# A change to a kernel

A Trainium2 kernel in raw Bass for eight cores. Each change is traced through the code before it is run; then its result is given, and at the end why.

## The inputs

From the reference program:

~~~python
kernel_name = 'mk_seq_postln_d1_jaxref_2048_489fbf'
def setup_inputs(seed: int = 0):
    np.random.seed(seed)
    _w = jnp.asarray
    def _L0_attn_setup():
        import jax, jax.numpy as jnp
        import numpy as np
        B, S, H = (4, 2048, 2048)
        key = jax.random.key(seed)
        k1, k2, k3 = jax.random.split(key, 3)
        xav_qkv = float(np.sqrt(6.0 / (H + 3 * H)))
        xav_out = float(np.sqrt(6.0 / (H + H)))
        return {'hidden_states': jax.random.normal(k1, (B, S, H), dtype=jnp.float32), 'w_qkv': jax.random.uniform(k2, (3 * H, H), minval=-xav_qkv, maxval=xav_qkv, dtype=jnp.float32), 'b_qkv': jnp.zeros((3 * H,), dtype=jnp.float32), 'w_out': jax.random.uniform(k3, (H, H), minval=-xav_out, maxval=xav_out, dtype=jnp.float32), 'b_out': jnp.zeros((H,), dtype=jnp.float32)}
    _L0_attn_in = _L0_attn_setup()
    def _L0_ffn_setup():
        import jax, jax.numpy as jnp
        import numpy as np
        B, S, D, H = (8, 4096, 2048, 5120)
        def ternarize_weight(w):
            abs_mean = jnp.maximum(jnp.mean(jnp.abs(w)), 1e-05)
            thr = 0.7 * abs_mean
            one = jnp.ones((), dtype=w.dtype)
            q = jnp.where(w > thr, one, jnp.where(w < -thr, -one, jnp.zeros((), dtype=w.dtype)))
            return w + jax.lax.stop_gradient(q * abs_mean - w)
        key = jax.random.key(seed)
        k1, k2, k3 = jax.random.split(key, 3)
        x = jax.random.normal(k1, (B, S, D), dtype=jnp.float32)
        w_fc = jax.random.normal(k2, (H, D), dtype=jnp.float32) / np.sqrt(D).astype(np.float32)
        w_proj = jax.random.normal(k3, (D, H), dtype=jnp.float32) / np.sqrt(H).astype(np.float32)
        return {'x': x, 'w_fc': w_fc, 'w_proj': w_proj}
    _L0_ffn_in = _L0_ffn_setup()
    _d = {
        "L0_attn_hidden_states": _L0_attn_in["hidden_states"],
        "L0_attn_w_qkv": _L0_attn_in["w_qkv"],
        "L0_attn_b_qkv": _L0_attn_in["b_qkv"],
        "L0_attn_w_out": _L0_attn_in["w_out"],
        "L0_attn_b_out": _L0_attn_in["b_out"],
        "L0_ffn_w_fc": _L0_ffn_in["w_fc"],
        "L0_ffn_w_proj": _L0_ffn_in["w_proj"],
    }
    _x0 = _d["L0_attn_hidden_states"]
    _d["L0_attn_hidden_states"] = jax.random.normal(jax.random.fold_in(jax.random.key(seed), 1), (8, 2048, 2048), dtype=_x0.dtype)
    del _x0
    return _d
~~~

## The kernel

This version passes the check below. Parts that the changes do not touch are left out, as marked.

~~~python
import contextlib
import numpy as np
import concourse.bass as bass
import concourse.mybir as mybir
from concourse.bass_utils import run_bass_kernel_spmd
# ... lines 6 to 11 stand in the diff
KB = 1024
ENGINES = ("sync", "gpsimd", "scalar", "vector", "tensor")
ENGSEM = {"vector": "sV", "scalar": "sA", "gpsimd": "sG", "tensor": "sP"}
ORDER = (1, 6, 7, 5, 2, 3, 4)
BANK = {1: 0, 2: 0, 6: 1, 5: 1, 3: 1, 7: 2, 4: 2}
# ... lines 17 to 19 left out
TERN_B = {1: 0, 2: 2, 3: 3, 5: 4, 6: 5, 7: 6, 4: 7}
# ... lines 21 to 23 left out
class Prog:
    def __init__(self, nc):
        self.nc = nc
        self.queue = {e: [] for e in ENGINES}
        self.total = {}
    def op(self, eng, fn, waits=(), mark=True):
        tok = None
        waits = list(waits)
        if mark:
            sem = ENGSEM[eng]
            n = self.total.get(sem, 0)
            if eng != "tensor" and n > 1:
                waits.append((sem, n - 1))
            self.total[sem] = n + 1
            tok = (sem, n + 1)
        self.queue[eng].append((fn, [t for t in waits if t is not None],
                                (tok[0], 1) if mark else None))
        return tok
    def dma(self, eng, out, in_, sem, waits=()):
        self.total[sem] = self.total.get(sem, 0) + 16
        self.queue[eng].append((lambda e: e.dma_start(out=out, in_=in_),
                                [t for t in waits if t is not None], (sem, 16)))
        return (sem, self.total[sem])
    def finalize(self):
        nc = self.nc
        handles = {}
        with contextlib.ExitStack() as stack:
            for name in self.total:
                handles[name] = stack.enter_context(nc.semaphore(name))
            with nc.Block() as block:
                def make(eng_name):
                    def run(eng):
                        passed = {}
                        for fn, waits, inc in self.queue[eng_name]:
                            for sem, v in waits:
                                if passed.get(sem, 0) < v:
                                    eng.wait_ge(handles[sem], v)
                                    passed[sem] = v
                            ins = fn(eng)
                            if inc is not None:
                                ins.then_inc(handles[inc[0]], inc[1])
# ... lines 65 to 70 left out
def build_core():
    nc = bass.Bass("TRN2", target_bir_lowering=False)
    def ext(name, shape):
        return nc.dram_tensor(name, shape, F32, kind="ExternalInput").ap()
    xt_in = ext("xt", [2, 8, 128, 2048])
    x_in = ext("x", [2048, 2048])
# ... lines 77 to 81 left out
    bout_in = ext("bout", [128, 2048])
    out_hbm = nc.dram_tensor("out", [2048, 2048], F32, kind="ExternalOutput").ap()
    def scratch(name, shape, dt=BF16):
        return nc.dram_tensor(name, shape, dt).ap()
    xs = scratch("xs", [7, 128, 8192])
    qs = scratch("qs", [2, 7, 128, 8192])
    ks = scratch("ks", [2, 2, 7, 128, 4096])
    vs = scratch("vs", [2, 2, 7, 128, 4096])
    wos = scratch("wos", [2, 7, 128, 8192])
# ... lines 91 to 102 stand in the diff
    def region(name, off, size):
        assert off + size <= AREA, (name, off)
# ... lines 105 to 111 stand in the diff
            if r_off <= off and off + n * size <= r_off + r_size:
                part = ap[:, (off - r_off) // 2:(off - r_off + n * size) // 2]
                return part if dt == BF16 else part.bitcast(dt)
        raise AssertionError((off, n))
# ... lines 116 to 122 left out
    RINV, RS1, NMR1, RS2, NMR2, MV = 0, 16, 32, 48, 64, 80
    CEPS, CABS, CMEAN, CTHR, CNTHR, CS, MCOL = 82, 83, 85, 87, 89, 91, 92
    def col(c, n=1):
        return st[:, c:c + n]
# ... lines 127 to 131 left out
    STG0 = 176 * KB
# ... lines 133 to 143 left out
    pb = [nc.alloc_psum_tensor("pb%d" % i, [128, 512], F32).ap() for i in range(8)]
    P = Prog(nc)
    P.op("gpsimd", lambda e: e.memset(idn, 0.0))
    t_idn = P.op("gpsimd", lambda e: e.affine_select(
        out=idn, in_=idn, compare_op=AL.not_equal, fill=1.0, base=0,
        pattern=[[-1, 128]], channel_multiplier=1), waits=[("sG", P.total["sG"])])
# ... lines 150 to 154 left out
    def stage_take(n=1):
        i = stage_pos[0]
        if n == 2 and i % 2:
            i = (i + 1) % 8
        stage_pos[0] = (i + n) % 8
        free = [t for k in range(i, i + n) for t in stage_free[k]]
        return i, free
    def stage_store(i, n, outs_ins, waits, held=()):
        toks = None
        for out, in_ in outs_ins:
            toks = P.dma("gpsimd", out, in_, "dG%d" % i, waits=waits)
        for k in range(i, i + n):
            stage_free[k] = [toks] + list(held)
        return toks
    def all_stages():
        return [t for free in stage_free for t in free]
    def engines_now():
        return [(x, P.total[x]) for x in ("sV", "sA", "sG")]
    ready = {}
    done = set()
    def stored(key, tok):
        have = ready.setdefault(key, {})
        have[tok[0]] = max(have.get(tok[0], 0), tok[1])
    def when(key):
        assert key in done, key
# ... lines 180 to 192 stand in the diff
            def commit(t):
                stored(key, stage_store(i, 1, store_aps(p, at(raw, 2 * width, BF16)), [t]))
            return vh, vl, free, commit
        return place
    def pieces(src, toks, kind, place, buf, split=False):
        (s11, s12, s21, s22), (t11, t12, t21, t22) = src, toks
        us = 0.69 if buf[0].shape[1] == 512 else 0.43
        def arith(out, a, b, op, waits):
            return P.op("vector", lambda e: e.tensor_tensor(out, a, b, op=op), waits=waits)
# ... lines 202 to 208 stand in the diff
            ap, vh, vl, t, commit = h
            t = P.op("vector", lambda e: e.tensor_tensor(vl, ap, vh, op=AL.subtract), waits=[t])
            commit(t)
            return t
        b1, b3, b2, b4 = buf
# ... lines 214 to 259 left out
        return aps
    def to_a_tokens(dst, kt):
        def aps(p, sl):
# ... lines 263 to 271 stand in the diff
    srcp_pos = [0]
    class Task:
        def __init__(self, keys, src, body, src_wait=None, load_eng="gpsimd"):
# ... lines 275 to 278 left out
        def load(self):
            if self.loaded is None:
                i = srcp_pos[0]
                srcp_pos[0] ^= 1
                waits = list(srcp_free[i])
                if self.src_wait is not None:
                    waits += when(self.src_wait)
                tok = P.dma(self.load_eng, srcp[i], self.src, "d%s%d" % (self.load_eng, i), waits=waits)
# ... lines 287 to 291 left out
    tasks = []
# ... lines 293 to 295 left out
    def task_step():
        t = tasks[0]
        if t.gen is None:
            t.start()
            if len(tasks) > 1 and tasks[1].loaded is None and (
                    tasks[1].src_wait is None or tasks[1].src_wait in done):
                if srcp_free[srcp_pos[0]] is not None:
                    tasks[1].load()
        try:
            return next(t.gen)
        except StopIteration as e:
            srcp_free[t.loaded[0]] = e.value
            tasks.pop(0)
            for k in t.keys:
                done.add(k)
            return 0.0
# ... lines 312 to 319 left out
        while key not in done:
# ... lines 321 to 328 left out
    def prep_task(kind, src, key, store_aps, last, eng="gpsimd"):
# ... lines 330 to 335 left out
    def abs_task(src, c, key):
        def body(i, tok):
            t = P.op("scalar", lambda e: e.activation(
                srcp[i], srcp[i], AF.Abs, accum_out=absacc[:, c:c + 1]), waits=[tok])
# ... lines 340 to 345 left out
    thr_tok = [None, None]
    def tern_stats(w):
# ... lines 348 to 350 left out
        def part2():
            t1 = P.op("tensor", lambda e: e.matmul(
                pb[7][:, 0:1], ones, col(CABS + w), start=True, stop=True),
                waits=[t, t_const] + misc_free[1])
            t2 = P.op("vector", lambda e: e.tensor_scalar(
                col(CMEAN + w), pb[7][:, 0:1], INV_N, EPS, op0=AL.mult, op1=AL.max), waits=[t1])
            misc_free[1] = [t2]
            P.op("vector", lambda e: e.tensor_single_scalar(
                col(CTHR + w), col(CMEAN + w), 0.7, op=AL.mult), waits=[t2])
            t3 = P.op("vector", lambda e: e.tensor_single_scalar(
                col(CNTHR + w), col(CMEAN + w), -0.7, op=AL.mult), waits=[t2])
            thr_tok[w] = t3
            if w == 1:
                t4 = P.op("vector", lambda e: e.tensor_tensor(
                    col(CS), col(CMEAN), col(CMEAN), op=AL.mult), waits=[t2])
                t5 = P.op("vector", lambda e: e.tensor_tensor(
                    col(CS), col(CS), col(CMEAN + 1), op=AL.mult), waits=[t4])
                thr_tok[1] = t5
# ... lines 369 to 387 stand in the diff
                t4 = arith(s2, s1, q11, AL.subtract, [t3])
                t5 = arith(s4, q12, s2, AL.subtract, [t4])
            else:
                t3 = arith(s1, q12, q11, AL.subtract, [t2] + fb)
# ... lines 392 to 399 stand in the diff
    def tern_fc(quad, kg):
        d = fcs[quad][:, :, kg * 512:(kg + 1) * 512]
        return tern_task(0, wfc_in[quad, kg], ("fc", quad), "A",
                         (d[0:4].rearrange("r p c -> p r c"), d[4:8].rearrange("r p c -> p r c")),
                         kg == 3)
    def tern_pr(db, kt):
        d = prs[db][:, :, kt * 512:(kt + 1) * 512]
        return tern_task(1, wpr_in[db, kt], ("pr", db), "B",
                         (d[0:4].rearrange("r p c -> p r c"), d[4:8].rearrange("r p c -> p r c")),
                         kt == 19)
# ... lines 410 to 459 left out
        t2 = P.op("vector", lambda e: e.reciprocal(col(RINV + 8 * qb, 8), pb[6][:, 0:8]), waits=[t])
# ... lines 461 to 481 left out
        toks = []
# ... lines 483 to 494 left out
    bslots16 = {p: B0 + 16 * KB * i for i, p in enumerate(ORDER)}
# ... lines 496 to 498 left out
    bank_ok = {}
# ... lines 500 to 538 left out
        bank_ok[(g, 0)] = [s["c11"]]
    def to_operand(kind, key, place, bias_of=None):
        def run(p, g, tok):
            c = srce[g]
            bias = bias_of(g) if bias_of else None
            cadd(p, g, tok, c, bias)
            if p == 2:
                c11_copy(g, tok, c, bias)
            if p == 4:
                s = state[g]
                toks = [s["c11"], s["c12"], s["c21"], s["c22"]]
                o = (0, 1, 2, 3) if kind == "B" else (0, 2, 1, 3)
                t = run_all(pieces([c[i] for i in o], [toks[i] for i in o], kind,
                                   stage_place(kind, 512, BF16, key, place(g)), sums))
                srce_free[g] = [t, (ENGSEM["scalar"], P.total["sA"])]
        return run
    def to_scores(qb, kt_of, first):
        def run(p, g, tok):
# ... lines 557 to 560 left out
            if p == 4:
# ... lines 562 to 566 left out
                if first and g == 0:
                    m = P.op("vector", lambda e: e.tensor_tensor(
                        rm[qb], a[:, 0:1024], a[:, 1024:2048], op=AL.max), waits=toks + rm_guard)
                else:
                    m = P.op("vector", lambda e: e.tensor_tensor(
                        rm[qb], rm[qb], a[:, 0:1024], op=AL.max), waits=toks + [rm_tok[qb]])
# ... lines 573 to 577 left out
    yt = [[at(SRCP0 + 4 * KB * (2 * g + i), 1024, F32) for i in range(2)] for g in range(2)]
    yt_free = [[[], []], [[], []]]
    bout_t = at(SUM0 + 4 * KB, 1024, F32)
    bout_tok = [None]
    bn_tok = {}
    def stats(rt, chunk, ap, tok):
        bn_tok[rt] = P.op("vector", lambda e: e.bn_stats(
            bn[:, 24 * rt + 6 * chunk:24 * rt + 6 * chunk + 6], ap), waits=[tok])
    def row_scale(rt, rs, nmr):
        t = P.op("vector", lambda e: e.bn_aggr(col(MV, 2), bn[:, 24 * rt:24 * rt + 24]),
                 waits=[bn_tok[rt], mv_free[0]])
        t = P.op("scalar", lambda e: e.activation(
            col(rs + rt), col(MV + 1), AF.Sqrt, bias=col(CEPS)), waits=[t, t_const])
        t = P.op("vector", lambda e: e.reciprocal(col(rs + rt), col(rs + rt)), waits=[t])
        t = P.op("vector", lambda e: e.scalar_tensor_tensor(
            col(nmr + rt), col(MV), -1.0, col(rs + rt), op0=AL.mult, op1=AL.mult), waits=[t])
        mv_free[0] = t
        return t
    mv_free = [None]
# ... lines 597 to 609 stand in the diff
                t = fold(0, 0, pb[3 * g], tok)
                bank_ok[(g, 0)] = [t]
                finish(g, 0, 0, t)
            elif p == 5:
                finish(g, 1, 1, fold(1, 1, c[3], s["c22"]))
            elif p == 3:
                finish(g, 0, 1, fold(0, 1, c[1], s["c12"]))
            elif p == 4:
                t = fold(1, 0, c[2], s["c21"])
                srce_free[g] = [t]
                finish(g, 1, 0, t)
        return run
    def out_step(qb, qh, ob):
        loaded = {}
# ... lines 624 to 638 stand in the diff
            rt = qb * 8 + i * 4 + jt
            stats(rt, 2 * ob + j, yt[g][i][:, 512 * j:512 * (j + 1)], t)
            got[(g, i)] = got.get((g, i), 0) + 1
            if got[(g, i)] == 2:
                r0 = rows_of(qb, i, jt)
                t = P.dma("gpsimd", yraw[r0:r0 + 128, ob * 1024:(ob + 1) * 1024], yt[g][i],
                          "dW%d%d" % (g, i), waits=[t])
                yt_free[g][i] = [t, bn_tok[rt]]
                stored(("y", qb, qh), t)
                if ob == 1:
                    ln1_tok[rt] = row_scale(rt, RS1, NMR1)
# ... lines 650 to 658 stand in the diff
    yin_free = [[], []]
    ycp_free = [[]]
    y1t_queue = []
# ... lines 662 to 664 left out
        for kt in range(8):
            y1t_queue.append(dict(sb=sb, qh=qh, kt=kt, slot=y1t_no[0] % 2))
            y1t_no[0] += 1
    def y1t_load(y):
        sb, qh, kt, i = y["sb"], y["qh"], y["kt"], y["slot"]
        v = yin[i].rearrange("p (r i c) -> p r i c", r=4, i=2)
        for r in range(4):
            r0 = rows_of(sb, r // 2, 2 * qh + r % 2)
            src = yraw[r0:r0 + 128, :].rearrange("p (i c) -> p i c", i=2)[
                :, :, 128 * kt:128 * kt + 128]
            y["tok"] = P.dma("sync", v[:, r], src, "dI%d" % i,
                             waits=(yin_free[i] + when(("y", sb, qh))) if r == 0 else ())
    def y1t_norm(y):
        t = yin[y["slot"]]
        for r in range(4):
            rt = y["sb"] * 8 + (r // 2) * 4 + 2 * y["qh"] + r % 2
            y["ok"] = P.op("scalar", lambda e, r=r, rt=rt: e.activation(
                t[:, 256 * r:256 * (r + 1)], t[:, 256 * r:256 * (r + 1)], AF.Identity,
                bias=col(NMR1 + rt), scale=col(RS1 + rt)), waits=[y["tok"], ln1_tok[rt]])
    def y1t_turn(y):
        sb, qh, kt = y["sb"], y["qh"], y["kt"]
        key = ("y1", sb)
        v = yin[y["slot"]].rearrange("p (r i c) -> p r i c", r=4, i=2)
        pt = None
        for i in range(2):
# ... lines 690 to 693 left out
            cp = P.op("scalar", lambda e, i=i: e.copy(ycp[i], pb[6 + i]),
                      waits=[pt] + ycp_free[0])
# ... lines 696 to 702 left out
        ycp_free[0] = [x, (ENGSEM["scalar"], P.total["sA"])]
        if qh == 1 and kt == 7:
            done.add(key)
    def pump_y1t(n):
        for _ in range(n):
            if y1t_at["norm"]:
                y1t_turn(y1t_at["norm"])
            y1t_at["norm"] = None
            nxt = y1t_queue.pop(0) if y1t_queue else None
            if nxt:
                y1t_load(nxt)
            if y1t_at["load"]:
                y1t_norm(y1t_at["load"])
            y1t_at["norm"], y1t_at["load"] = y1t_at["load"], nxt
    def ensure_any(key):
        while key not in done:
            if y1t_queue or y1t_at["load"] or y1t_at["norm"]:
                pump_y1t(1)
            else:
# ... lines 722 to 728 stand in the diff
            cadd(p, g, tok, c, None)
            def act(i, name):
                s[name] = P.op("vector", lambda e: e.scalar_tensor_tensor(
                    c[i], c[i], 0.0, c[i], op0=AL.max, op1=AL.mult), waits=[s[name]])
            if p == 2:
                c11_copy(g, tok, c, None)
                act(0, "c11")
            elif p == 5:
                act(3, "c22")
            elif p == 3:
                act(1, "c12")
            elif p == 4:
                act(2, "c21")
# ... lines 742 to 830 stand in the diff
    def full_a(slot, g, kt, hl, dt=BF16):
# ... lines 832 to 841 stand in the diff
    for qb in range(2):
        for sb in range(2):
            for qh in range(2):
                last = (sb, qh) == (1, 1)
                def after(qb=qb):
                    done.add(("s", qb))
                    later(1, lambda: max_part1(qb))
                step("full", ("k", sb), lambda p, sb=sb, qh=qh: ks[sb, qh, p - 1], ("q", qb),
                     lambda p, qb=qb: qs[qb, p - 1],
                     to_scores(qb, lambda g, sb=sb, qh=qh: sb * 4 + qh * 2 + g, (sb, qh) == (0, 0)),
                     budget=6.0, after=after if last else None)
    for ob in range(2):
        for sb in range(2):
            for qh in range(2):
                last = (sb, qh) == (1, 1)
                step("full", ("v", sb), lambda p, sb=sb, qh=qh: vs[sb, qh, p - 1], ("wo", ob),
                     lambda p, ob=ob: wos[ob, p - 1],
                     to_operand("B", ("u", ob),
                                lambda g, ob=ob, sb=sb, qh=qh: to_b(us[ob], sb * 4 + qh * 2 + g)),
                     budget=6.0, after=(lambda ob=ob: done.add(("u", ob))) if last else None)
# ... lines 862 to 884 stand in the diff
        return [abs_task(src, c, ("abs", w) if c == 40 * w + 39 else None)
                for src, c in n_abs[40 * w:40 * w + 40]]
    def stats_task(w):
# ... lines 888 to 912 left out
        src = blocks_of(i)
# ... lines 914 to 920 left out
        src = blocks_of(i)
# ... lines 922 to 959 left out
    for kind, x in order[:10]:
        i, tok = raw_next()
# ... lines 962 to 980 left out
    for n in range(2 * len(groups)):
        unit_no[0] = n - 2 * len(groups)
        run_deferred()
        sb, quad, g = groups[n // 2]
# ... lines 985 to 1035 left out
        def add(out, p, b, x, waits):
            if b is None:
                return P.op("vector", lambda e: e.tensor_tensor(out, pb[p - 1], x, op=AL.add),
                            waits=[u[p]] + waits)
            return P.op("vector", lambda e: e.scalar_tensor_tensor(
                out, pb[p - 1], b, x, op0=AL.add, op1=AL.add), waits=[u[p], t_bqkv] + waits)
        t1 = P.op("scalar", lambda e, c=c: e.copy(c[1], pb[0]), waits=[u[1]] + free)
# ... lines 1043 to 1054 left out
        t5 = add(c[1], 5, None, c[2], [t6, t1])
# ... lines 1056 to 1065 left out
        if quad < 4:
            kind, key, aps = "B", ("q", sb), to_b(qs[sb], 2 * kq + g)
        elif quad < 8:
            kind, key, aps = "A", ("k", sb), to_a_tokens(ks[sb], 2 * kq + g)
        else:
            kind, key, aps = "A", ("v", sb), to_a_tokens(vs[sb], 2 * kq + g)
# ... lines 1072 to 1076 left out
            bank_ok[(g, b)] = bank_of_free[3 * g + b + 1]
    misc_free[0] = list(bank_of_free[7])
    srcp_free[:] = raw_free[:2]
    rm_guard[:] = raw_free[2] + [pe_end]
# ... lines 1081 to 1087 stand in the diff
    ring = ring2 = 0
    for u, (i, n) in enumerate(units):
        s = steps[i]
        p = ORDER[n]
        if s["kind"] == "full":
            ring = (ring + ring % 2) % 6
            chunks.append((u, 0, [ring, ring + 1], A0 + 4 * KB * ring, 4096, 0, 3))
            ring = (ring + 2) % 6
        elif s["kind"] == "fc":
# ... lines 1097 to 1106 stand in the diff
    for x in chunks:
        chunk_of.setdefault(x[0], []).append(x)
    next_chunk = [0]
    chunk_tok = {}
    def load_chunks(u):
        while next_chunk[0] < len(chunks):
            cu, c, cells, off, n, part, look = chunks[next_chunk[0]]
            if cu > u + look or any(cell_busy[k] for k in cells):
                return
            i, m = units[cu]
            s = steps[i]
            if s["akey"] not in done:
                if cu > u + 1:
# ... lines 1120 to 1130 stand in the diff
    b_tok = {}
    b_free = {p: [used[(2 * len(groups) - 1, p)]] for p in ORDER}
# ... lines 1133 to 1144 stand in the diff
        p = ORDER[n]
        opens = p in OPENS
        toks = [None, None]
        parts = chunk_of[u]
        for x in parts:
            _, c, cells, off, width, part, _ = x
            for g in range(2):
                bank = 3 * g + BANK[p]
                ops = []
                if s["kind"] == "full":
                    bo = bslots16[p]
                    for kt in range(8):
                        ah, al = full_a(off, g, kt, 0, s["ahi"]), full_a(off, g, kt, 1)
                        bh, bl = full_b(bo, kt, 0, s["bhi"]), full_b(bo, kt, 1)
                        ops += [(ah, bh), (ah, bl), (al, bh)]
# ... lines 1160 to 1174 stand in the diff
                    waits = []
# ... lines 1176 to 1182 stand in the diff
                             waits=waits, mark=end)
                    if end:
                        toks[g] = t
            for k in cells:
# ... lines 1187 to 1195 stand in the diff
        unit_no[0] = u
        run_deferred()
# ... lines 1198 to 1206 stand in the diff
            now = engines_now()
            bout_free[0] = now
            for g in range(2):
# ... lines 1210 to 1253 stand in the diff
_NC_CACHE = []
def kernel(L0_attn_hidden_states, L0_attn_w_qkv, L0_attn_b_qkv, L0_attn_w_out,
           L0_attn_b_out, L0_ffn_w_fc, L0_ffn_w_proj):
# ... lines 1257 to 1286 left out
~~~

## The check

Each version is built for the chip and then run in the instruction-level simulator with its race detector on. The run must end, and the outputs must be finite and agree with the reference within bounds. A version can fail by a data race, a semaphore race, a deadlock, NaN or inf, wrong values, a read of memory that it has not written, or a refusal by the build. The simulator fills memory that was never written with NaN and refuses most reads of bytes that still belong to an earlier tile. The race detector takes semaphore waits and drains, with what follows from them, as order. Queue order serves between TensorE's matmuls and transposes, except in the row-tile case below; on another engine it does not order a compute instruction's write after an earlier compute instruction's read, whatever the distance. It also counts as data races, when nothing orders them, two engines on one PSUM bank and 32-partition quadrant, reads included; two matmuls from different row tiles of one tiling mode into one bank and quadrant; and two Pool instructions in which different Q7 cores both read or both write the same 16 partitions, the cores being counted from each operand's start partition. A wait on an engine's compute instruction covers its earlier compute instructions. Most reads of SBUF or PSUM bytes last written under another tensor's name are refused, padding included.

## Change 1, to the kernel above

~~~diff
--- before.py
+++ after.py
@@ -6,6 +6,7 @@
 F32 = mybir.dt.float32
 BF16 = mybir.dt.bfloat16
 FP16 = mybir.dt.float16
+FP8 = mybir.dt.float8e4
 AL = mybir.AluOpType
 AF = mybir.ActivationFunctionType
 AX = mybir.AxisListType
@@ -91,12 +92,11 @@
     us = scratch("us", [2, 7, 128, 8192])
     es = scratch("es", [2, 2, 7, 128, 4096])
     y1s = scratch("y1s", [2, 7, 128, 8192])
-    fcs = scratch("fcs", [10, 8, 128, 2048])
-    prs = scratch("prs", [2, 8, 128, 10240])
-    hs = scratch("hs", [2, 2, 7, 128, 10240])
+    fcs = scratch("fcs", [10, 8, 128, 2048], FP8)
+    prs = scratch("prs", [2, 8, 128, 10240], FP8)
+    hs = scratch("hs", [2, 4, 7, 128, 5120])
     ss = scratch("ss", [2, 8, 128, 2048], F32)
     yraw = scratch("yraw", [2048, 2048], F32)
-    zraw = scratch("zraw", [2048, 1024], F32)
     AREA = 204 * KB
     base = (nc.sbuf_top - AREA) & ~31
     regions = []
@@ -105,7 +105,7 @@
         ap = nc.alloc_sbuf_tensor_at(name, [128, size // 2], BF16, offset=base + off).ap()
         regions.append((off, size, ap))
     def at(off, n, dt, of=None):
-        size = 4 if dt == F32 else 2
+        size = 4 if dt == F32 else 1 if dt == FP8 else 2
         for r_off, r_size, ap in regions:
             if of is not None and of != r_off:
                 continue
@@ -180,13 +180,13 @@
         return list(ready[key].items())
     sums = [at(SUM0 + 2 * KB * i, 512, F32) for i in range(4)]
     sum_half = [at(SUM0 + KB * i, 256, F32) for i in range(4)]
-    def stage_place(kind, width, hi_dt, key, store_aps):
+    def stage_place(kind, width, hi_dt, key, store_aps, parts=2):
         def place(p):
             i, free = stage_take()
             raw = STG0 + 2 * KB * i
             if kind == "A":
-                vh = at(raw, 1024, hi_dt).rearrange("p (a h c) -> p a h c", a=2, h=2)[:, :, 0, :]
-                vl = at(raw, 1024, BF16).rearrange("p (a h c) -> p a h c", a=2, h=2)[:, :, 1, :]
+                vh = at(raw, 1024, hi_dt).rearrange("p (a h c) -> p a h c", a=parts, h=2)[:, :, 0, :]
+                vl = at(raw, 1024, BF16).rearrange("p (a h c) -> p a h c", a=parts, h=2)[:, :, 1, :]
             else:
                 vh = at(raw, 2 * width, hi_dt)[:, 0:width]
                 vl = at(raw, 2 * width, BF16)[:, width:2 * width]
@@ -202,7 +202,7 @@
         def high(p, ap, waits):
             vh, vl, free, commit = place(p)
             if kind == "A" and len(vh.shape) == 3:
-                ap = ap.rearrange("p (a c) -> p a c", a=2)
+                ap = ap.rearrange("p (a c) -> p a c", a=vh.shape[1])
             t = P.op("scalar", lambda e: e.activation(vh, ap, AF.Copy), waits=waits + free)
             return ap, vh, vl, t, commit
         def low(h):
@@ -263,9 +263,10 @@
             return [(dst[:, p - 1, :, kt * 512:(kt + 1) * 512].rearrange("q p c -> p q c"),
                      sl.rearrange("p (q c) -> p q c", q=2))]
         return aps
-    def to_a_weights(dst, kg):
+    def to_a_rows(dst, kt):
         def aps(p, sl):
-            return [(dst[p - 1, :, kg * 1024:(kg + 1) * 1024], sl)]
+            return [(dst[:, p - 1, :, kt * 256:(kt + 1) * 256].rearrange("j p c -> p j c"),
+                     sl.rearrange("p (j c) -> p j c", j=4))]
         return aps
     srcp = [at(SRCP0 + 8 * KB * i, 2048, F32) for i in range(2)] + [at(RM0 + 4 * KB, 2048, F32)]
     srcp_free = [[], []]
@@ -369,19 +370,19 @@
         later(2, part2)
     def tern_task(w, src, key, kind, dst_q, last):
         def body(i, tok):
-            a, fa = stage_take(2)
-            q = at(STG0 + 2 * KB * a, 2048, BF16)
+            a, fa = stage_take()
+            q = at(STG0 + 2 * KB * a, 2048, FP8)
             t1 = P.op("vector", lambda e: e.tensor_scalar(
-                q, srcp[i], col(CNTHR + w), None, op0=AL.is_lt), waits=[tok, thr_tok[w]] + fa)
+                q, srcp[i], col(CNTHR + w), None, op0=AL.is_lt, saturate=False), waits=[tok, thr_tok[w]] + fa)
             t2 = P.op("vector", lambda e: e.scalar_tensor_tensor(
-                q, srcp[i], col(CTHR + w), q, op0=AL.is_gt, op1=AL.subtract), waits=[t1])
+                q, srcp[i], col(CTHR + w), q, op0=AL.is_gt, op1=AL.subtract, saturate=False), waits=[t1])
             yield 3.6
-            b, fb = stage_take(2)
-            s = at(STG0 + 2 * KB * b, 2048, BF16)
+            b, fb = stage_take()
+            s = at(STG0 + 2 * KB * b, 2048, FP8)
             q11, q12, q21, q22 = [q[:, 512 * k:512 * (k + 1)] for k in range(4)]
             s1, s2, s3, s4 = [s[:, 512 * k:512 * (k + 1)] for k in range(4)]
             def arith(out, x, y, op, waits):
-                return P.op("vector", lambda e: e.tensor_tensor(out, x, y, op=op), waits=waits)
+                return P.op("vector", lambda e: e.tensor_tensor(out, x, y, op=op, saturate=False), waits=waits)
             if kind == "A":
                 t3 = arith(s1, q21, q22, AL.add, [t2] + fb)
                 arith(s3, q11, q21, AL.subtract, [])
@@ -392,8 +393,8 @@
                 arith(s3, q22, q12, AL.subtract, [])
                 t4 = arith(s2, q22, s1, AL.subtract, [t3])
                 t5 = arith(s4, q21, s2, AL.subtract, [t4])
-            stored(key, stage_store(a, 2, [(dst_q[0], q.rearrange("p (r c) -> p r c", r=4))], [t2], [t5]))
-            stored(key, stage_store(b, 2, [(dst_q[1], s.rearrange("p (r c) -> p r c", r=4))], [t5]))
+            stored(key, stage_store(a, 1, [(dst_q[0], q.rearrange("p (r c) -> p r c", r=4))], [t2], [t5]))
+            stored(key, stage_store(b, 1, [(dst_q[1], s.rearrange("p (r c) -> p r c", r=4))], [t5]))
             yield 1.8
             return [t2]
         return Task([key] if last else [], src, body)
@@ -597,13 +598,13 @@
     ln1_tok = {}
     def rows_of(sb, i, jt):
         return sb * 1024 + i * 512 + jt * 128
-    def to_rows(tiles, scale_of, c_waits, finish):
+    def to_rows(tile_of, scale_of, c_waits, finish):
         def run(p, g, tok):
             c = srce[g]
             s = state[g]
             cadd(p, g, tok, c, None)
             def fold(i, j, ap, t):
-                y = (tiles or zt)[g][i][:, 512 * j:512 * (j + 1)]
+                y = tile_of(g, i, j)
                 return P.op("vector", lambda e: e.scalar_tensor_tensor(
                     y, ap, scale_of(g, i), y, op0=AL.mult, op1=AL.add), waits=[t] + c_waits(g, i))
             if p == 2:
@@ -624,15 +625,20 @@
         got = {}
         def begin():
             if qh == 0 and qb == 0:
-                bout_tok[0] = P.dma("sync", bout_t, bout_in[:, ob * 1024:(ob + 1) * 1024], "dC",
+                bout_tok[0] = P.dma("gpsimd", bout_t, bout_in[:, ob * 1024:(ob + 1) * 1024], "dD",
                                     waits=bout_free[0])
             for g in range(2):
                 for i in range(2):
                     r0 = rows_of(qb, i, 2 * qh + g)
-                    t = P.dma("gpsimd", yt[g][i], x_in[r0:r0 + 128, ob * 1024:(ob + 1) * 1024],
-                              "dY%d%d" % (g, i), waits=yt_free[g][i])
-                    loaded[(g, i)] = P.op("gpsimd", lambda e, g=g, i=i: e.tensor_tensor(
-                        yt[g][i], yt[g][i], bout_t, op=AL.add), waits=[t, bout_tok[0]])
+                    loaded[(g, i)] = P.dma("gpsimd", yt[g][i],
+                                           x_in[r0:r0 + 128, ob * 1024:(ob + 1) * 1024],
+                                           "dY%d%d" % (g, i), waits=yt_free[g][i])
+        def begin2():
+            for g in range(2):
+                for i in range(2):
+                    loaded[(g, i)] = P.op("vector", lambda e, g=g, i=i: e.tensor_tensor(
+                        yt[g][i], yt[g][i], bout_t, op=AL.add),
+                        waits=[loaded[(g, i)], bout_tok[0]])
             bout_free[0] = [loaded[(1, 1)]]
         def finish(g, i, j, t):
             jt = 2 * qh + g
@@ -650,9 +656,9 @@
                     if (g, i) == (1, 1):
                         done.add(("y", qb, qh))
                         later(2, lambda: add_y1t(qb, qh))
-        run = to_rows(yt, lambda g, i: col(RINV + qb * 8 + i * 4 + 2 * qh + g),
+        run = to_rows(lambda g, i, j: yt[g][i][:, 512 * j:512 * (j + 1)], lambda g, i: col(RINV + qb * 8 + i * 4 + 2 * qh + g),
                       lambda g, i: [loaded[(g, i)], rinv_tok[qb]], finish)
-        return begin, run
+        return begin, begin2, run
     bout_free = [[]]
     yin = [at(RM0 + 4 * KB * i, 1024, F32) for i in range(2)]
     ycp = [at(RM0 + 8 * KB + 2 * KB * i, 512, F32) for i in range(2)]
@@ -722,7 +728,6 @@
                 assert tasks, key
                 task_step()
     def to_hidden(sb, quad):
-        base_run = None
         def run(p, g, tok):
             c = srce[g]
             s = state[g]
@@ -742,89 +747,60 @@
                 t = run_all(pieces([c[0], c[2], c[1], c[3]],
                                    [s["c11"], s["c21"], s["c12"], s["c22"]], "A", stage_place(
                                        "A", 512, BF16, ("h", sb),
-                                       to_a_tokens(hs[sb], 2 * quad + g)), sums))
+                                       to_a_rows(hs[sb], 2 * quad + g), 4), sums))
                 srce_free[g] = [t, (ENGSEM["scalar"], P.total["sA"])]
         return run
     SRCE2 = 162 * KB
-    zt_off = (178 * KB, 182 * KB, 186 * KB, 190 * KB)
-    zt_free = [[[], []], [[], []]]
-    a2_off = (152 * KB, 194 * KB, 142 * KB)
-    ln2_tok = {}
-    def ffn2_step(sb, qh, db, last):
+    zt_off = [178 * KB + 2 * KB * k for k in range(7)] + [140 * KB]
+    zt_free = [[[] for _ in range(4)] for _ in range(2)]
+    a2_off = (192 * KB, 152 * KB, 142 * KB)
+    def ffn2_step(sb, jt):
         loaded = {}
-        got = {}
+        got = [0, 0]
         def begin():
-            for g in range(2):
-                for i in range(2):
-                    jt = 2 * qh + g
-                    r0 = rows_of(sb, i, jt)
-                    rt = sb * 8 + i * 4 + jt
-                    t = P.dma("gpsimd", zt[g][i], yraw[r0:r0 + 128, db * 1024:(db + 1) * 1024],
-                              "dY%d%d" % (g, i), waits=zt_free[g][i])
-                    loaded[(g, i)] = P.op("scalar", lambda e, g=g, i=i, rt=rt: e.activation(
-                        zt[g][i], zt[g][i], AF.Identity, bias=col(NMR1 + rt), scale=col(RS1 + rt)),
-                        waits=[t, ln1_tok[rt]])
+            for i in range(2):
+                r0 = rows_of(sb, i, jt)
+                for k in range(4):
+                    loaded[(i, k)] = P.dma("gpsimd", zt[i][k], yraw[r0:r0 + 128, 512 * k:512 * (k + 1)],
+                                           "dZ%d%d" % (i, k), waits=zt_free[i][k])
+        def begin2():
+            for i in range(2):
+                rt = sb * 8 + i * 4 + jt
+                for k in range(4):
+                    loaded[(i, k)] = P.op("scalar", lambda e, i=i, k=k, rt=rt: e.activation(
+                        zt[i][k], zt[i][k], AF.Identity, bias=col(NMR1 + rt), scale=col(RS1 + rt)),
+                        waits=[loaded[(i, k)], ln1_tok[rt]])
         def finish(g, i, j, t):
-            jt = 2 * qh + g
             rt = sb * 8 + i * 4 + jt
-            stats(rt, 2 * db + j, zt[g][i][:, 512 * j:512 * (j + 1)], t)
-            got[(g, i)] = got.get((g, i), 0) + 1
-            if got[(g, i)] < 2:
+            stats(rt, 2 * g + j, zt[i][2 * g + j], t)
+            got[i] += 1
+            if got[i] < 4:
                 return
             r0 = rows_of(sb, i, jt)
-            if db == 0:
-                t = P.dma("gpsimd", zraw[r0:r0 + 128, :], zt[g][i], "dW%d%d" % (g, i), waits=[t])
-                zt_free[g][i] = [t, bn_tok[rt]]
-                stored(("z", rt), t)
-                done.add(("z", rt))
-                return
             n = row_scale(rt, RS2, NMR2)
-            def apply(ap, waits):
-                return P.op("scalar", lambda e: e.activation(
-                    ap, ap, AF.Identity, bias=col(NMR2 + rt), scale=col(RS2 + rt)), waits=waits)
-            a = apply(zt[g][i], [n])
-            t = P.dma("gpsimd", out_hbm[r0:r0 + 128, 1024:2048], zt[g][i], "dW%d%d" % (g, i),
-                      waits=[a])
-            if last:
-                z, zl = early[(g, i)]
-            else:
-                z = zt[g][i]
-                zl = P.dma("gpsimd", z, zraw[r0:r0 + 128, :], "dY%d%d" % (g, i),
-                           waits=[t] + when(("z", rt)))
-            a = apply(z, [zl, n])
-            t = P.dma("gpsimd", out_hbm[r0:r0 + 128, 0:1024], z, "dO%d%d" % (g, i), waits=[a])
-            zt_free[g][i] = [t]
-        early = {}
-        def load_early(tok):
-            for g in range(2):
-                for i in range(2):
-                    jt = 2 * qh + g
-                    rt = sb * 8 + i * 4 + jt
-                    r0 = rows_of(sb, i, jt)
-                    z = early_z[2 * g + i]
-                    zl = P.dma("sync", z, zraw[r0:r0 + 128, :], "dZ%d%d" % (g, i),
-                               waits=[tok] + when(("z", rt)))
-                    early[(g, i)] = (z, zl)
-        rows = to_rows(None, lambda g, i: col(CS), lambda g, i: [loaded[(g, i)], thr_tok[1]], finish)
-        def run(p, g, tok):
-            rows(p, g, tok)
-            if last and p == 1 and g == 1:
-                load_early(tok)
-        return begin, run
+            for k in range(4):
+                a = P.op("scalar", lambda e, i=i, k=k, rt=rt: e.activation(
+                    zt[i][k], zt[i][k], AF.Identity, bias=col(NMR2 + rt), scale=col(RS2 + rt)),
+                    waits=[n])
+                t = P.dma("gpsimd", out_hbm[r0:r0 + 128, 512 * k:512 * (k + 1)], zt[i][k],
+                          "dO%d%d" % (i, k), waits=[a])
+                zt_free[i][k] = [t]
+        run = to_rows(lambda g, i, j: zt[i][2 * g + j], lambda g, i: col(CS),
+                      lambda g, i: [loaded[(i, 2 * g)], loaded[(i, 2 * g + 1)], thr_tok[1]], finish)
+        return begin, begin2, run
     main_regions = list(regions)
     regions.clear()
-    for k in range(7):
-        region("bw%d" % k, 20 * KB * k, 20 * KB)
+    for k in range(14):
+        region("bw%d" % k, 10 * KB * k, 10 * KB)
     for k in range(3):
         region("aw%d" % k, a2_off[k], 10 * KB)
     for g in range(2):
         region("cw%d" % g, SRCE2 + 8 * KB * g, 8 * KB)
-        for i in range(2):
-            region("z%d%d" % (g, i), zt_off[2 * g + i], 4 * KB)
+    for k in range(8):
+        region("z%d" % k, zt_off[k], 2 * KB)
     srce2 = [[at(SRCE2 + 8 * KB * g + 2 * KB * k, 512, F32) for k in range(4)] for g in range(2)]
-    zt = [[at(zt_off[2 * g + i], 1024, F32) for i in range(2)] for g in range(2)]
-    early_z = [at(4 * KB * k, 1024, F32) for k in range(4)]
-    b2 = {p: at(20 * KB * i, 10240, BF16) for i, p in enumerate(ORDER)}
+    zt = [[at(zt_off[4 * i + k], 512, F32) for k in range(4)] for i in range(2)]
+    b2 = {(p, d): at(10 * KB * (2 * i + d), 10240, FP8) for i, p in enumerate(ORDER) for d in range(2)}
     a2 = [at(a2_off[k], 5120, BF16) for k in range(3)]
     regions[:] = main_regions
     steps = []
@@ -832,10 +808,10 @@
         return at(slot, 4096, dt)[:, kt * 512 + hl * 256 + g * 128:kt * 512 + hl * 256 + g * 128 + 128]
     def full_b(slot, kt, hl, dt=BF16):
         return at(slot, 8192, dt)[:, kt * 1024 + hl * 512:kt * 1024 + hl * 512 + 512]
-    def step(kind, akey, asrc, bkey, bsrc, run, begin=None, budget=0.0, y1t=0, ahi=BF16, bhi=BF16,
-             after=None):
+    def step(kind, akey, asrc, bkey, bsrc, run, begin=None, begin2=None, budget=0.0, y1t=0,
+             ahi=BF16, bhi=BF16, after=None):
         steps.append(dict(kind=kind, akey=akey, asrc=asrc, bkey=bkey, bsrc=bsrc, run=run,
-                          begin=begin, budget=budget, y1t=y1t, ahi=ahi, bhi=bhi, after=after))
+                          begin=begin, begin2=begin2, budget=budget, y1t=y1t, ahi=ahi, bhi=bhi, after=after))
     def bias_cols(quad):
         return lambda g: (bqkv[:, 4 * quad + g:4 * quad + g + 1],
                           bqkv[:, 4 * quad + 2 + g:4 * quad + 2 + g + 1])
@@ -862,23 +838,21 @@
     for ob in range(2):
         for qb in range(2):
             for qh in range(2):
-                begin, run = out_step(qb, qh, ob)
+                begin, begin2, run = out_step(qb, qh, ob)
                 step("full", ("e", qb), lambda p, qb=qb, qh=qh: es[qb, qh, p - 1], ("u", ob),
-                     lambda p, ob=ob: us[ob, p - 1], run, begin=begin, budget=0.0,
-                     y1t=1 if ob else 0, ahi=FP16)
+                     lambda p, ob=ob: us[ob, p - 1], run, begin=begin, begin2=begin2,
+                     budget=0.0, y1t=1 if ob else 0, ahi=FP16)
     for sb in range(2):
         for quad in range(10):
             step("fc", ("fc", quad), lambda p, quad=quad: fcs[quad, TERN_A[p]], ("y1", sb),
-                 lambda p, sb=sb: y1s[sb, p - 1], to_hidden(sb, quad), y1t=(quad % 2 + 1) if sb == 0 else 0,
+                 lambda p, sb=sb: y1s[sb, p - 1], to_hidden(sb, quad), budget=2.0, y1t=0.5 if sb == 0 else 0,
                  bhi=FP16,
                  after=(lambda sb=sb: done.add(("h", sb))) if quad == 9 else None)
-    for db in range(2):
-        for sb in range(2):
-            for qh in range(2):
-                last = (db, sb, qh) == (1, 1, 1)
-                begin, run = ffn2_step(sb, qh, db, last)
-                step("pr", ("h", sb), lambda p, sb=sb, qh=qh: hs[sb, qh, p - 1], ("pr", db),
-                     lambda p, db=db: prs[db, TERN_B[p]], run, begin=begin)
+    for sb in range(2):
+        for jt in range(4):
+            begin, begin2, run = ffn2_step(sb, jt)
+            step("pr", ("h", sb), lambda p, sb=sb, jt=jt: hs[sb, jt, p - 1], ("pr", 1),
+                 lambda p: None, run, begin=begin, begin2=begin2)
     n_abs = [(wfc_in[q, k], 4 * q + k) for q in range(10) for k in range(4)] + \
         [(wpr_in[d, k], 40 + 20 * d + k) for d in range(2) for k in range(20)]
     def abs_group(w):
@@ -1081,7 +1055,6 @@
     racc_free[0] = raw_free[2] + [pe_end]
     tasks.extend(t for t, _ in background)
     tasks.extend([tern_fc(q, k) for q in range(10) for k in range(4)])
-    tasks.extend([tern_pr(d, k) for d in range(2) for k in range(20)])
     units = [(i, n) for i in range(len(steps)) for n in range(7)]
     cell_free = [[pe_end] for _ in range(6)]
     chunks = []
@@ -1097,10 +1070,9 @@
             chunks.append((u, 0, [ring], A0 + 4 * KB * ring, 2048, 0, 6))
             ring = (ring + 1) % 6
         else:
-            for c in range(2):
-                k = 6 + ring2 % 3
-                ring2 += 1
-                chunks.append((u, c, [k], k - 6, 5120, c, 2))
+            k = 6 + ring2 % 3
+            ring2 += 1
+            chunks.append((u, 0, [k], k - 6, 5120, 0, 2))
     cell_free += [[] for _ in range(3)]
     cell_busy = [False] * 8 + [True]
     chunk_of = {}
@@ -1120,11 +1092,10 @@
                     return
                 ensure_any(s["akey"])
             src = s["asrc"](ORDER[m])
-            if s["kind"] == "pr":
-                src = src[:, 5120 * part:5120 * (part + 1)]
             waits = [t for k in cells for t in cell_free[k]] + when(s["akey"])
-            chunk_tok[(cu, c)] = P.dma("sync", a2[off] if s["kind"] == "pr" else at(off, n, BF16), src, "dA%d" % cells[0],
-                                       waits=waits)
+            chunk_tok[(cu, c)] = P.dma(
+                "sync", a2[off] if s["kind"] == "pr" else at(off, n, FP8 if s["kind"] == "fc" else BF16),
+                src, "dA%d" % cells[0], waits=waits)
             for k in cells:
                 cell_busy[k] = True
             next_chunk[0] += 1
@@ -1133,12 +1104,12 @@
     def load_b(i, p):
         s = steps[i]
         ensure_any(s["bkey"])
-        if s["kind"] == "pr":
-            dst = b2[p]
-        else:
-            dst = at(bslots16[p], 8192, BF16)
-        b_tok[p] = P.dma("sync", dst, s["bsrc"](p), "dB%d" % p,
+        b_tok[p] = P.dma("sync", at(bslots16[p], 8192, BF16), s["bsrc"](p), "dB%d" % p,
                          waits=b_free.get(p, []) + when(s["bkey"]))
+    def load_b2(k, waits):
+        p, d = ORDER[k // 2], k % 2
+        b_tok[(p, d)] = P.dma("sync", b2[(p, d)], prs[d, TERN_B[p]], "dP%d" % k,
+                              waits=waits + when(("pr", d)))
     def product(u):
         i, n = units[u]
         s = steps[i]
@@ -1160,15 +1131,14 @@
                 elif s["kind"] == "fc":
                     bo = bslots16[p]
                     for kt in range(8):
-                        a = at(off, 2048, BF16)[:, kt * 256 + g * 128:kt * 256 + g * 128 + 128]
+                        a = at(off, 2048, FP8)[:, kt * 256 + g * 128:kt * 256 + g * 128 + 128]
                         ops += [(a, full_b(bo, kt, 0, s["bhi"])), (a, full_b(bo, kt, 1))]
                 else:
-                    for kt in range(10):
-                        b = b2[p][:, (10 * part + kt) * 512:(10 * part + kt + 1) * 512]
-                        a = a2[off]
+                    for kt in range(20):
+                        b = b2[(p, g)][:, kt * 512:(kt + 1) * 512]
                         for hl in range(2):
-                            o = kt * 512 + hl * 256 + g * 128
-                            ops.append((a[:, o:o + 128], b))
+                            o = kt * 256 + hl * 128
+                            ops.append((a2[off][:, o:o + 128], b))
                 for k, (lhs, rhs) in enumerate(ops):
                     first = k == 0 and c == 0
                     end = k == len(ops) - 1
@@ -1176,7 +1146,8 @@
                     if k == 0:
                         waits = [chunk_tok[(u, c)]]
                         if c == 0:
-                            waits += [b_tok[p]] + bank_ok.get((g, BANK[p]), [])
+                            waits += [b_tok[(p, g) if s["kind"] == "pr" else p]]
+                            waits += bank_ok.get((g, BANK[p]), [])
                     t = P.op("tensor", lambda e, lhs=lhs, rhs=rhs, bank=bank,
                              go=(first and opens), end=(end and x is parts[-1]): e.matmul(
                                  pb[bank], lhs, rhs, start=go, stop=end, skip_group_check=True),
@@ -1187,9 +1158,11 @@
                 cell_free[k] = [toks[1]]
                 cell_busy[k] = False
         return p, toks
-    for p in ORDER:
+    y1t_due = [0.0]
+    load_b(0, ORDER[0])
+    load_chunks(0)
+    for p in ORDER[1:]:
         load_b(0, p)
-    load_chunks(0)
     for u in range(len(units)):
         i, n = units[u]
         s = steps[i]
@@ -1198,9 +1171,15 @@
         if s["kind"] == "pr" and n == 0 and steps[i - 1]["kind"] == "fc":
             for g in range(2):
                 srce[g] = srce2[g]
+        if n == 0 and s["kind"] == "fc" and steps[i - 1]["kind"] == "full":
+            for g in range(2):
+                srcp_free[g] = yt_free[g][0] + yt_free[g][1]
+            tasks.extend([tern_pr(d, k) for d in range(2) for k in range(20)])
         if n == 0 and s["kind"] == "fc" and steps[i + 1]["kind"] == "pr":
-            cell_free[6] = [t for a in yt_free for b in a for t in b]
-            cell_free[7] = yin_free[0] + yin_free[1] + ycp_free[0]
+            while tasks:
+                task_step()
+            cell_free[6] = yin_free[0] + yin_free[1] + ycp_free[0]
+            cell_free[7] = srcp_free[0] + srcp_free[1]
         load_chunks(u)
         if n == 0 and s["akey"][0] == "e" and steps[i - 1]["akey"][0] == "v":
             assert not tasks
@@ -1210,44 +1189,47 @@
                 yt_free[g] = [now, now]
             yin_free[:] = [now, now]
             ycp_free[0] = now
-        if n == 0 and s["begin"]:
-            s["begin"]()
         p, toks = product(u)
         b_free[p] = [toks[1]]
         nxt = steps[i + 1] if i + 1 < len(steps) else None
         if nxt is not None and nxt["bkey"] != s["bkey"]:
-            if nxt["kind"] == s["kind"] or (nxt["kind"] == "fc" and s["kind"] == "full"):
+            if nxt["kind"] != "pr":
                 load_b(i + 1, p)
-            elif n >= 1 and n < 6:
-                q = ORDER[n - 1]
-                b_free[q] = list(b_free[ORDER[n - 1]]) + [toks[1]]
-                if n - 1 < 4:
-                    load_b(i + 1, q)
+            elif n < 6:
+                for k in range(14):
+                    if (10 * k + 9) // 16 == n:
+                        load_b2(k, [toks[1]])
         if p == 4:
             finish_begun()
         for g in range(2):
             s["run"](p, g, toks[g])
         if n == 6 and s["after"]:
             s["after"]()
+        if n == 0 and s["begin"]:
+            s["begin"]()
+        if n == 2 and s["begin2"]:
+            s["begin2"]()
         if nxt is not None and nxt["kind"] == "pr" and s["kind"] == "fc" and n == 6:
-            tail = [toks[1]] + engines_now() + all_stages()
-            for q in ORDER[4:]:
-                b_free[q] = tail
-                load_b(i + 1, q)
+            tail = [toks[1]] + engines_now() + all_stages() + cell_free[7]
+            for k in range(14):
+                if (10 * k + 9) // 16 >= 6:
+                    load_b2(k, tail if k == 13 else [toks[1]])
             cell_free[8] = tail
             cell_busy[8] = False
+            for k in range(4):
+                zt_free[0][k] = tail
+                zt_free[1][k] = tail
             for g in range(2):
-                zt_free[g] = [tail, tail]
                 srce_free[g] = tail
         if s["kind"] != "pr":
             pump(s["budget"])
-            pump_y1t(s["y1t"])
-            if s["kind"] == "full" and s["akey"][0] == "e":
-                pass
+            y1t_due[0] += s["y1t"]
+            if y1t_due[0] >= 1:
+                y1t_due[0] -= 1
+                pump_y1t(1)
         if u + 1 < len(units):
             load_chunks(u + 1)
-    finals = [("dW%d%d" % (g, i), P.total["dW%d%d" % (g, i)]) for g in range(2) for i in range(2)]
-    finals += [("dO%d%d" % (g, i), P.total["dO%d%d" % (g, i)]) for g in range(2) for i in range(2)]
+    finals = [("dO%d%d" % (i, k), P.total["dO%d%d" % (i, k)]) for i in range(2) for k in range(4)]
     P.op("sync", lambda e: e.nop(), waits=finals, mark=False)
     P.finalize()
     return nc
~~~

### Trace

1. Hunks in order.
 - FP8 dtype. `fcs`, `prs` become FP8; `hs` becomes [2,4,7,128,5120]; `zraw` goes; `at` gains a 1-byte size.
 - `stage_place` gains `parts`; `high` uses `vh.shape[1]`; `to_a_rows` replaces `to_a_weights`.
 - `tern_task`: `stage_take()` of one 2 KiB slot each for `q` and `s`, FP8, `saturate=False`.
 - `to_rows` takes `tile_of`; `out_step` splits into `begin`/`begin2`, with bout on semaphore `dD` and the adds on vector.
 - `ffn2_step`: one step per `jt`, all 2048 columns, tiles `zt[i][k]`, semaphores `dZ`, `dO`.
 - Regions: 14 `bw` of 10 KiB, `aw`, `cw`, 8 `z`.
 - Steps: fc gets `budget=2.0` and `y1t=0.5` for sb 0; pr is 8 steps.
 - `tern_pr` tasks move from the early list to the first fc unit.
 - Chunks: one per pr unit; `load_b2` with `dP0..13`; the transition code; `y1t_due`; finals.

2. FP8 values. `q` is -1, 0 or 1; the chained sums stay small integers (at most 4 in magnitude), exact in e4m3. Bytes: 2048 × 1 = 2 KiB, one stage slot. `at` halves byte offsets, all even. The fc chunk is written and read as `at(off, 2048, FP8)`, under the same region. Mixed FP8 stationary and FP16/BF16 moving operands: the Trainium skill does not say they are refused. The `saturate` keyword cannot be settled from the printed lines.

3. `hs` layout. `to_a_rows` writes `kt * 256:(kt + 1) * 256` with kt = 2·quad+g, 0 to 19, ending at 5120. With `parts=4` each row block holds 128 high then 128 low. The pr matmul reads `o = kt * 256 + hl * 128`. It agrees.

4. Final memory map, in KiB: bw 0-140, z7 140-142, aw2 142-152, aw1 152-162, cw 162-178, z0-z6 178-192, aw0 192-202. Nothing overlaps and the limit is 204.
 `load_b2(k)` goes out when `(10 * k + 9) // 16 == n`: k=0 at n=0; k=1,2 at n=1 (ends at 20 and 30, freed slots end at 32); k=8 at n=5 (ends 90, freed to 96). At n=6, k=9..13 follow. The old spacing of 16 KiB slots against 20 KiB loads fits B0 = 0; the constant itself is left out. k=13 waits `tail`, which carries PE, the three engine counts, the stages and the srcp tokens. The PE wait covers its earlier reads.

5. Do the z tiles meet stage traffic? Stage lies at 176-192 and `zt_free` is `tail`, including `all_stages()`. `begin` runs after the first pr product, after `tail` is set. Closed by `zt_free[0][k] = tail`.

6. Is `yraw` ordered before the `dZ` loads? They carry no `when(("y", ...))`. But `y1t_load` waits those stores, `y1t_norm` on scalar waits the load, and `tail` waits scalar. Closed through `engines_now()`.

7. `begin2` at n=2: ORDER gives p=1,6,7,5,2,3,4. The first `fold` is p=5 at n=3, so `loaded` then holds the engine token. In ffn2, `got[0]` reaches 4 at p=3, g=1, and `got[1]` at p=4, g=1. `row_scale` is a later vector op than folds and bn reads, and each apply waits it. The next `dZ` waits `dO`. No semaphore has two DMAs in flight.

8. Cells 6 and 7: at the last fc step's n=0, all tasks are drained first, then `cell_free[7] = srcp_free[0] + srcp_free[1]`. The first pr chunk looks two units ahead, so it loads after that. Closed.

9. `tern_pr` now runs inside the fc steps. `srcp_free[g] = yt_free[g][0] + yt_free[g][1]` guards srcp; `yt[g]` starts at SRCP0 + 8g KiB, the same bytes. The stage ring remains. A task takes slot a before `yield 3.6`, and only after the yield takes b and calls `stage_store(a, ...)`. Until that store, `stage_free[a]` holds the previous user's token. Can another user run between?

10. For `to_hidden` the pieces run at p==4, and `if p == 4: finish_begun()` stands before them. By its name and place it completes begun tasks, so that user closes.

11. The other user is the y1 transposition. In one unit `pump(s["budget"])` runs, then `pump_y1t(1)` when `y1t_due` reaches 1. No `finish_begun()` stands between them in the printed loop. Before the change tasks and y1t work did not coexist: `assert not tasks` stood at the first e step, and all tern tasks were listed earlier. Now 40 tern_pr tasks enter at the first fc unit.
 Are y1t items left then? ("y",1,0) finishes at the end of the third ob=1 step and its eight items enter about two units later; ("y",1,1) enters after the last e step. About twelve items remain, at one per two fc units.

12. What state does the pump leave? Task steps cost 3.6, then 1.8, then 0.0 against a budget of 2.0. If the pump steps while budget remains (its body is left out), unit 0 performs the first half of task 0; later units perform its second half, its end, and the first half of task 1. A task is then suspended at the 3.6 yield after some of these units.

13. Now a y1t turn. It copies both halves into `ycp`; `sum_half` supplies 256-wide buffers for `pieces`, which places seven products, one `stage_take()` each. The call lies in left-out lines, so the count is inferred. With a = x the turn takes x+1 to x+7 mod 8. The task resumes and `b, fb = stage_take()` returns x again.

14. Consequence: `q` and `s` are the same 2 KiB. `fb` holds only the former user's token. `arith(s1, q21/q22 ...)` overwrites q11. The q store to `dst_q[0]` waits only `[t2]`, while vector writes s1..s4 in that slot after t2, with nothing waiting for that DMA. The DMA read and the vector writes are unordered: a data race, with wrong ternary pieces beside it. The former two-slot takes would have had the same fault if tasks and turns had met; here the change makes them meet.

15. `load_b` and `ensure_any` add no stage use between a task's halves other than y1t turns. `y1t_due` counts 1 per ob=1 e unit as before. Finals cover every `dO`, the only output writers.

16. Weighing: layout, transition and FFN2 rewrite close. The deciding place is the stage ring shared by a suspended `tern_task` and `y1t_turn`; only an unseen guard in the turn or the pump would prevent the alias, and no printed line supplies one. The forecast is a data race on a stage slot between the q store and the vector writes of `s`, ahead of wrong values; FP8 operand legality is a smaller risk.

Verdict before the run: it fails with a data race (chance of passing: 39 in 100).

### Result

The version failed with a data race.

~~~text
RaceCondition: Single-core race (core 0)
WRITE(stg_56) without proper synchronization with prior op READ(stg_56) that updates dG5 to 1920, but this WRITE only waited on dG5 >= 1904. The prior op is SDMA packets on SWDGE queue 0 (qPoolDynamic) engines 0,1,2,3,4,5,6,7,8,9,10,11,12,13,14,15 (#1106 on engine 0).
Prior Instruction I-3991 :  PL DMACopy out=[dt.float8e4@prs_set+512:[[10240, 128], [1310720, 4], [1, 512]]] in=[dt.float8e4@stg_56_set+10240:[[16384, 128], [512, 4], [1, 512]]] queue=qPoolDynamic mode=Copy oob_is_err=True cce_op=AluOpType.bypass single_packet=False ant_dge_precooked=False  update:S[dG5]+=16
Current Instruction I-23630 : DVE TensorTensor out=[dt.float8e4@stg_56_set+10240:[[16384, 128], [1, 512]]] in=[dt.float8e4@stg_56_set+10752:[[16384, 128], [1, 512]], dt.float8e4@stg_56_set+10240:[[16384, 128], [1, 512]]] op=AluOpType.subtract  update:S[sV]++1
~~~

## Trying a fix

Step 13 found this. The write is `arith(s1, q12, q11, ...)`: output +10240, inputs +10752 and +10240, so `s` and `q` share slot 5. The read is task (0, 1)'s q store, raising dG5 to 1920; `fb` gives only 1904. A begun task must finish before every `y1t_turn`, including those from `ensure_any`.

~~~diff
--- before.py
+++ after.py
@@ -713,4 +713,5 @@
         for _ in range(n):
             if y1t_at["norm"]:
+                finish_begun()
                 y1t_turn(y1t_at["norm"])
             y1t_at["norm"] = None
~~~

With the call inside `pump_y1t`, neither the unit loop nor `ensure_any` can take seven slots between a task's two takes, and `q` and `s` stay on neighbouring slots. The body of `finish_begun` is left out; its use before the pieces makes it likely to complete `tasks[0]` only. No space or semaphore count changes. The FFN2 transition, the memory map and the z tiles lie later and may hide another fault, though their waits recount well. Chance of passing: 80 in 100.

The patched version passed the check.

The run confirms that completing a begun task before `y1t_turn` closes the race; the patched version was not run on a chip. It cures the fault: `finish_begun()` puts both takes and both `stored(...)` calls of a begun task ahead of the turn. What `finish_begun` does and the turn's seven takes rest on left-out lines. Given up is the suspension of a `tern_task` across a turn. Both printed callers of `pump_y1t` are covered.

## Why change 1 failed

The rule is in the message: a compute engine's write must wait for an earlier DMA's read of the same bytes; the Trainium skill's DMA page gives the completion semaphore as the order to wait on. Before the change, `assert not tasks` at the first e step kept begun tasks and turns apart. A chip would be harmed: `q` itself is overwritten, and the store can read the wrong quarters.

The trace in hindsight. The forecast was right. Steps 9, 13 and 14 decided it.

Step 14 is inexact in "The former two-slot takes would have had the same fault": with seven single takes from x+2, the last is x+8, which is slot x itself, so the turn's own piece would have met the suspended `q` there. The next two-slot take would round x+9 up to x+10, mod 8 x+2, so `s` would not have met `q`: a related fault, not the same one.

Step 14 also quotes the wrong branch in "`arith(s1, q21/q22 ...)` overwrites q11": that is kind "A", while `tern_pr` passes "B", whose first write is `t3 = arith(s1, q12, q11, AL.subtract, [t2] + fb)`; it overwrites q11 all the same.

Step 7's "No semaphore has two DMAs in flight" holds for the `dZ` and `dO` traffic but not for the whole kernel: `y1t_load` puts four loads in flight on one `dI` semaphore. That is safe because `y1t_norm` waits for the count after all four.

Steps 10, 12 and 13 rested on left-out bodies of `finish_begun`, `pump` and `y1t_turn`. The patched version adds one call, directly before `y1t_turn`, and passes, which bears out the turn as the user that brought the ring back to a; the message puts both takes on slot 5, so the single takes between them number seven modulo 8, but that one turn makes all seven stays inferred. Step 16's smaller risk, FP8 operand legality, did not come true in the check.

To carry over. When a generator takes a ring slot, yields, and records the slot's release only after resuming, count the takes other users can make in between whenever a change lets new users run beside it or alters the slots per take.
